# A change to a kernel

A Trainium2 kernel in raw Bass. Each change is traced through the code before it is run; then its result is given, and at the end why.

## The inputs

The reference program's inputs, by name, type and shape:

~~~text
x: float32 [8, 128, 256]
ctx_2048: float32 [8, 128, 256]
L0_attn_W_in: float32 [768, 256]
L0_attn_b_in: float32 [768]
L0_attn_W_out: float32 [256, 256]
L0_attn_b_out: float32 [256]
L0_xattn_W_fc: float32 [256, 256]
L0_xattn_b_fc: float32 [256]
L0_xattn_W_q: float32 [256, 256]
L0_xattn_b_q: float32 [256]
L0_xattn_W_k: float32 [256, 256]
L0_xattn_b_k: float32 [256]
L0_xattn_W_v: float32 [256, 256, 1, 1]
L0_xattn_b_v: float32 [256]
L0_ffn_gate_weight: float32 [64, 256]
L0_ffn_gate_up_weights: float32 [64, 256, 192]
L0_ffn_down_weights: float32 [64, 96, 256]
L1_attn_Wq: float32 [256, 256]
L1_attn_bq: float32 [256]
L1_attn_Wk: float32 [256, 256]
L1_attn_bk: float32 [256]
L1_attn_Wv: float32 [256, 256]
L1_attn_bv: float32 [256]
L1_attn_Wg: float32 [256, 256]
L1_attn_bg: float32 [256]
L1_attn_Wo: float32 [256, 256]
L1_attn_bo: float32 [256]
L1_xattn_Wq: float32 [512, 256]
L1_xattn_Wk: float32 [256, 64]
L1_xattn_Wv: float32 [256, 64]
L1_xattn_Wsk: float32 [256, 64]
L1_xattn_Wsv: float32 [256, 64]
L1_xattn_Wo: float32 [256, 256]
L1_ffn_router_weight: float32 [8, 256]
L1_ffn_gate_up_proj: float32 [8, 352, 256]
L1_ffn_down_proj: float32 [8, 256, 176]
L1_ffn_sh_gate_w: float32 [704, 256]
L1_ffn_sh_up_w: float32 [704, 256]
L1_ffn_sh_down_w: float32 [256, 704]
L1_ffn_shared_gate_w: float32 [1, 256]
~~~

## The kernel

This version passes the check below. Parts that the changes do not touch are left out, as marked.

~~~python
from contextlib import ExitStack
import numpy as np
import concourse.bass as bass
from concourse import mybir
F32 = mybir.dt.float32
F32R = mybir.dt.float32r
BF16 = mybir.dt.bfloat16
ALU = mybir.AluOpType
ACT = mybir.ActivationFunctionType
AX = mybir.AxisListType
P = 128
B = 8
# ... lines 13 to 31 left out
def build(nc, a, out):
    ctx = ExitStack()
    with ctx:
# ... lines 35 to 165 left out
        combine = {L: nc.dram_tensor(f"combine_{L}", [BLOCKS[L] * P // RUN[L], T], F32).ap() for L in "CF"}
        shared_row = nc.dram_tensor("shared_row", [1, T], F32).ap()
        ps = ctx.enter_context(nc.psum_tensor("ps", [P, 8, HALF], F32))
# ... lines 169 to 207 left out
        def at(n):
            return n if 0 <= n < B else None
# ... lines 210 to 216 left out
        def moe_loads(sp, L):
# ... lines 218 to 234 left out
            rows = combine[L][0:n_e * runs].rearrange("(k e) t -> k e t", e=n_e)
            sp.dma_start(rows[0], cT[0:n_e, :]).then_inc(S(f"{L}_out0"), 16)
            if L == "F":
                sp.dma_start(shared_row, cT[E1:E1 + 1, :]).then_inc(S("shared_out"), 16)
            for k in range(1, runs):
                sp.dma_start(rows[k], cT[0:n_e, :]).then_inc(S(f"{L}_out"), 16)
            sp.wait_ge(S(f"{L}_out0"), 16)
            for k in range(2, NW):
                per = P // RUN[L]
                at = k * per % n_e
                sp.dma_start(wbc[k][:, :], bc(combine[L][at:at + per], 1, RUN[L])).then_inc(S(f"m_t{k}"), 16)
# ... lines 246 to 272 left out
        def _(sp):
# ... lines 274 to 302 left out
            def maxima_rows(b, r):
                for n, (part, have) in enumerate(((mhi, "E_mhi"), (mlo, "E_mlo"))):
# ... lines 305 to 311 left out
            for t in range(B + 1):
                ep, es = at(t), at(t - 1)
# ... lines 314 to 345 left out
        def pe_self_cross(pe):
# ... lines 347 to 385 left out
            def scores(i):
# ... lines 387 to 391 left out
                if L == "A":
                    for r in range(4):
                        for n in range(2):
                            rows, out = bass.ds(64 * n, 64), 64 * (n ^ r % 2)
                            pe.matmul(ps[out:out + 64, r, :], ident16[rows, rows], bc(causal[r % 2][rows, :], 1, 4),
# ... lines 397 to 399 left out
                for c in range(C):
                    for r in range(4):
                        lo = slice(32 * r, 32 * r + 32)
                        mm = pe.matmul(ps[:, r, c * D:(c + 1) * D], qT[i % 2][lo, c, :], k2[i % 2][lo, c],
# ... lines 404 to 422 left out
            def values(i, u):
                pe.wait_ge(S("pc"), 4 * i + 2 * u + 2)
                if u == 0:
                    pe.wait_ge(S("v"), i + 1)
                    if i > 0:
                        pe.wait_ge(S("ot"), i)
                    if i >= B - 2:
                        pe.wait_ge(S("ref"), 2 * min(i + 3 - B, B))
                for c in range(C):
                    for m in range(4):
                        head, j = 8 * c + 4 * u + m, (m // 2) * 4 + 2 * c + m % 2
                        mm = pe.matmul(OB[32 * m:32 * m + 32, (2 * c + u) * P:(2 * c + u + 1) * P],
                                       v[i % 2][:, head * VW:(head + 1) * VW], pT[u][:, j * P:(j + 1) * P],
                                       start=True, stop=True, tile_position=(0, 32 * m))
                mm.then_inc(S("pv"), 1)
            def out_rows(i):
                pe.wait_ge(S("ot"), i + 1)
                pe.wait_ge(S("z"), i + 1)
                for k in range(4):
                    mm = pe.transpose(MB[:, k * P:(k + 1) * P], oT[:, 0, k * P:(k + 1) * P], ident[:, :])
                mm.then_inc(S("otr"), 1)
            def out_T(i):
                pe.wait_ge(S("an"), i + 1)
                for k in range(C):
                    mm = pe.transpose(MB[:, k * P:(k + 1) * P], an[:, k * P:(k + 1) * P], ident[:, :])
                mm.then_inc(S("A_atr"), 1)
            def out_project(i):
                pe.wait_ge(S("A_at"), i + 1)
                if i >= 2:
                    pe.wait_ge(S("xt"), i)
                pe_rows(pe, MB[:, D:2 * D], W["A", "wo"], aT).then_inc(S("y"), 1)
            def ref_rows(i):
                pe.wait_ge(S("an"), i + 1)
                pe.wait_ge(S("xt"), i)
                for k in range(C):
                    mm = pe.transpose(MB[:, D + k * P:D + (k + 1) * P], refT[i % 4][:, k, :], ident[:, :])
                mm.then_inc(S("y"), 1)
            def x_T(i):
                L, b = item(i)
                pe.wait_ge(S("xn"), i + 1)
                pe.wait_ge(S("an"), min(i + 3, 2 * B))
                pe.wait_ge(S("z"), min(i + 3, 2 * B + 1))
                pe.wait_ge(S("xt"), i + 1)
                for k in range(C):
                    mm = pe.transpose(MB[:, D + k * P:D + (k + 1) * P], X[:, b, k * P:(k + 1) * P], ident[:, :])
                mm.then_inc(S("xtr"), 1)
            loaded(pe, "A0")
            for t in range(2 * B + 5):
                (lc, _), (lp, _), (lv, _), (lo, _), (ly, _), (lx, _) = (item(t - n) for n in range(6))
                if lp:
                    project_keys(t - 1)
                if ly == "A":
                    out_project(t - 4)
                if ly == "B":
                    ref_rows(t - 4)
                if t == 2 * B + 3:
                    pe.wait_ge(S("pc"), 8 * B)
                    pe_gate_up(pe, "C", 0, 0, 0, (0,))
                if lo:
                    values(t - 3, 1)
                if lp:
                    project_values(t - 1)
                    project_queries(t - 1)
                if lc == "B":
                    sup_context(t)
                if t == 2 * B + 1:
                    pe.wait_ge(S("v"), 2 * B)
                    pe_keep_pace(pe, 5, 5)
                elif t == 2 * B + 2:
                    pe_keep_pace(pe, 5, 3)
                if lo:
                    out_rows(t - 3)
                if lv:
                    first_transposes(t - 2)
                if lp:
                    scores(t - 1)
                if lc == "B":
                    ref_context(t)
                if t == 2 * B + 1:
                    pe_keep_pace(pe, 6, 3)
                if lv:
                    second_transposes(t - 2, 0)
                if t == 2 * B + 2:
                    pe_keep_pace(pe, 5, 4)
                elif t == 2 * B + 4:
                    pe_gate_up(pe, "C", 0, 0, 0, (1,))
                    pe_keep_pace(pe, 6, 4)
                if lx:
                    x_T(t - 5)
                if lo == "A":
                    out_T(t - 3)
                if lv:
                    second_transposes(t - 2, 1)
                    values(t - 2, 0)
                if t == 2 * B + 1:
                    pe.wait_ge(S("sub"), 4 * B - 1)
                    pe_logits(pe, "B", range(4))
                elif t == 2 * B + 2:
                    pe_logits(pe, "B", (4,))
                elif t == 2 * B + 3:
                    pe_logits(pe, "B", (5,))
                elif t == 2 * B + 4:
                    pe_logits(pe, "B", (6,))
        LATE = {B + 1: (B - 4,), B + 2: (B - 3, B - 2), B + 3: (B - 1,)}
        def preset(k):
            return k % 3 == 0
        def presets(n):
            return sum(preset(m % STEPS) for m in range(n - 2))
        def pe_linear_cross(pe):
            def project(b):
                if b > 0:
                    pe.wait_ge(S("D_rb"), 2 * b)
                    pe.wait_ge(S("D_ra"), b)
                    pe.wait_ge(S("D_v"), b)
                for n, w in enumerate(("wqk", "wgv")):
                    pe.matmul(ps[:, n, :], ones96[:, :], brow[:, n * HALF:(n + 1) * HALF], start=True, stop=False)
                    for k in range(C):
                        mm = pe.matmul(ps[:, n, :], XT[:, k, tok(b)], W["D", w][:, k, :], start=False, stop=(k == C - 1))
                    mm.then_inc(S("D_qkps" if n == 0 else "D_gvps"), 1)
            def sums(b):
                u = b % 2
                pe.wait_ge(S("D_f"), b + 1)
                if b > 0:
                    pe.wait_ge(S("D_qf"), b)
                for c in range(C):
                    mm = pe.transpose(ps[:, 2, c * P:(c + 1) * P], f[u][:, c * P:(c + 1) * P], ident[:, :])
                mm.then_inc(S("D_qfps"), 1)
                pe.wait_ge(S("D_v"), b + 1)
                if b > 0:
                    pe.wait_ge(S("D_gm"), b)
                for n, rows in enumerate((P // 2, P)):
                    for c in range(C):
                        for r in range(2):
                            k0, v0 = D + c * P + r * 64, c * D + r * P
                            mm = pe.matmul(ps[64 * r:64 * r + 64, 3, (n * C + c) * P:(n * C + c + 1) * P],
                                           f[u][0:rows, k0:k0 + 64], v[u][0:rows, v0:v0 + P], start=True, stop=True,
                                           tile_position=(0, 64 * r), skip_group_check=True)
                mm.then_inc(S("D_gmps"), 1)
            def numerators(b):
                if b > 0:
                    pe.wait_ge(S("D_an"), b)
                if b < 2:
                    pe_keep_pace(pe, 5, 3)
                pe.wait_ge(S("D_qf"), b + 1)
                pe.wait_ge(S("D_gm"), b + 1)
                for c in range(C):
                    for n in range(2):
                        for r in range(2):
                            mm = pe.matmul(ps[64 * n:64 * n + 64, 4 + r, c * P:(c + 1) * P],
                                           qfT[64 * r:64 * r + 64, c, 64 * n:64 * n + 64], gm[64 * r:64 * r + 64, n, c, :],
                                           start=True, stop=True, tile_position=(64 * r, 64 * n), skip_group_check=True)
                mm.then_inc(S("D_num"), 1)
            def linear_out_T(b):
                pe.wait_ge(S("D_an"), b + 1)
                pe.wait_ge(S("D_at"), b) if b > 0 else None
                for k in range(C):
                    mm = pe.transpose(MB[:, k * P:(k + 1) * P], an[:, k * P:(k + 1) * P], ident[:, :])
                mm.then_inc(S("D_atr"), 1)
            def linear_project(b):
                pe.wait_ge(S("D_at"), b + 1)
                pe.wait_ge(S("z"), nb("D", b + 1))
                y_ = ps[:, 6, 0:D]
                pe.matmul(y_, ones96[:, :], brow[:, 2 * HALF:], start=True, stop=False)
                for k in range(C):
                    mm = pe.matmul(y_, aT[:, k, :], W["D", "wo"][:, k, :], start=False, stop=(k == C - 1))
                mm.then_inc(S("y"), 1)
            def linear_x_T(b):
                pe.wait_ge(S("xn"), nb("D", b + 1))
                pe.wait_ge(S("xt"), nb("D", b + 1))
                for k in range(C):
                    mm = pe.transpose(MB[:, D + k * P:D + (k + 1) * P], X[:, b, k * P:(k + 1) * P], ident[:, :])
                mm.then_inc(S("xtr"), 1)
            LAST = {0: ps[:, 5, :], 1: ps[:, 3, :]}
            def last_out_rows(r):
                pe.wait_ge(S("E_ot"), 2 * B - 1 + r)
                pe.wait_ge(S("E_exp"), B * STEPS)
                for j in range(G1):
# ... lines 600 to 619 left out
            def x_T(b):
                pe.wait_ge(S("xn"), nb("E", b + 1))
                for k in range(C):
                    mm = pe.transpose(MB[:, k * P:(k + 1) * P], X[:, b, k * P:(k + 1) * P], ident[:, :])
                mm.then_inc(S("xtr"), 1)
# ... lines 625 to 638 left out
            def keys_values(b):
# ... lines 640 to 647 left out
                for at_, lo, toks, wn, src in ((0, 0, early, "wv", XT), (0, 64, early, "wsv", CTXT),
                                               (64, 0, tok(b), "wsv", CTXT),
                                               (128, 0, late, "wv", XT), (128, 64, early, "wv", XT)):
                    rows = P if at_ == 64 else 64
                    for k in range(C):
                        mm = pe.matmul(PROJ[lo:lo + rows, D + at_:D + at_ + 64], src[:, k, toks], W["E", wn][:, k, :],
                                       start=(k == 0), stop=(k == C - 1), tile_position=(0, lo))
# ... lines 655 to 719 left out
                        mm = pe.matmul(bank[:, i * D:(i + 1) * D], k_[t][0:KM, 64:192], q_[0:KM, g0 + i, 0],
                                       start=False, stop=True, skip_group_check=True)
                else:
                    g = g0 + k % 3 - 1
                    if n < 3 or not preset(k):
                        pe.matmul(bank, ident16[:, :],
                                  bc(tmask[1][:, :].rearrange("p (n q) -> p n q", n=2), 2, 4), start=True, stop=False,
                                  skip_group_check=True)
                    for i in range(2):
                        mm = pe.matmul(bank[:, i * D:(i + 1) * D], k_[t][0:KM, (1 - i) * P:(2 - i) * P], q_[0:KM, g, 1],
                                       start=False, stop=True, skip_group_check=True)
                mm.then_inc(S("E_sts"), 1)
            def values(b, r):
                n0 = b * STEPS + 6 * r
                v_ = ring(b)[2]
                pe.wait_ge(S("E_exp"), n0 + 6)
                if b == 0 and r == 0:
                    pe.wait_ge(S("z"), nb("D", B + 1))
                else:
                    pe.wait_ge(S("E_ot"), 2 * b + r)
                for tile_ in range(3):
                    for i in range(4):
                        g, lo = 4 * r + i, 32 * i
                        if tile_ == 0:
                            p_ = PRING[(n0 + 3 * (i // 2)) % 8][:, (i % 2) * D:(i % 2 + 1) * D]
                        else:
                            p_ = PRING[(n0 + 3 * (i // 2) + 1 + i % 2) % 8][:, (tile_ - 1) * D:tile_ * D]
                        at_ = (tile_ * KV1 + g) * VW
                        mm = pe.matmul(OBK[lo:lo + VW, (tile_ > 0) * D:(tile_ > 0) * D + D], v_[:, at_:at_ + VW], p_,
                                       start=(tile_ < 2), stop=(tile_ != 1), tile_position=(0, lo),
                                       skip_group_check=True)
                mm.then_inc(S("E_pv"), 1)
            def out_rows(b, r):
                pe.wait_ge(S("E_ot"), 2 * b + r + 1)
                if r == 0:
                    pe.wait_ge(S("xt"), nb("E", b + 1))
                else:
                    pe.wait_ge(S("E_an"), 2 * b + 1)
                for j in range(G1):
                    mm = pe.transpose(MB[:, j * P:(j + 1) * P], oT[:, r, (j % 2 * 2 + j // 2) * P:(j % 2 * 2 + j // 2 + 1) * P], ident[:, :])
                mm.then_inc(S("E_otr"), 1)
            loaded(pe, "D")
            pe.wait_ge(S("xt"), nb("C", 5))
            pe.wait_ge(S("brow"), 2)
            for t in range(B + 1):
                if at(t - 2) is not None:
                    numerators(t - 2)
                if at(t - 5) is not None:
                    linear_x_T(t - 5)
                if at(t - 3) is not None:
                    linear_out_T(t - 3)
                if at(t) is not None:
                    project(t)
                else:
                    loaded(pe, "E")
                    queries(0)
                if t == 0:
                    pe_expert_x_T(pe, 1)
                elif t == 1:
                    pe.wait_ge(S("xt"), nb("D", 1))
                if at(t - 1) is not None:
                    sums(t - 1)
                if t == B:
                    keys_values(0)
                if at(t - 3) is not None:
                    linear_project(t - 3)
            for t in range(B + 1, 2 * B + 2):
                dn, do, dx = at(t - 2), at(t - 3), LATE.get(t, ())
                ep, es, ev, ef, el = (at(t - B - n) for n in range(5))
                for k in range(STEPS):
                    if k == 0 and dn is not None:
                        numerators(dn)
                    if k % 3 == 0 and k // 3 < len(dx):
                        linear_x_T(dx[k // 3])
                    if k == 0 and do is not None:
                        linear_out_T(do)
                    if es is not None:
                        scores(es, k)
                    if k == 4 and ef is not None:
                        out_rows(ef, 0)
                    if k == 4 and ep is not None:
                        keys_values(ep)
                    if k == 6 and ef is not None:
                        out_rows(ef, 1)
                    if k == 7 and es is not None:
                        maxima_T(es, 0)
                    if ev is not None:
                        scores_T(ev, k)
                    if k == 0 and ev is not None:
                        maxima_T(ev, 1)
                    if k == 1 and ef is not None:
                        values(ef, 1)
                    if k == 1 and el is not None:
                        x_T(el)
                    if k == 1 and ep is not None:
                        queries(ep)
                    if k == 2 and do is not None:
                        linear_project(do)
                    if k == 8 and ef is not None:
                        out_T(ef)
                    if k == 8 and ev is not None:
                        values(ev, 0)
                    if k == 9 and ef is not None:
                        out_project(ef)
                    if k == 10 and t == 2 * B + 1:
                        pe.wait_ge(S("E_mhi"), 2 * B)
                        pe.wait_ge(S("E_mlo"), 2 * B)
                        pe.wait_ge(S("E_red"), B * STEPS)
# ... lines 828 to 831 left out
            values(B - 1, 1)
            x_T(B - 2)
# ... lines 834 to 841 left out
            x_T(B - 1)
# ... lines 843 to 850 left out
        def pe_combine_T(pe, L, h):
            w, cm = RW[L], ROUTE[L]["cm"]
            pe.wait_ge(S(f"{L}_cm"), (2 if L == "E" else 1) * (h + 1))
            for b in range(4):
                at = (4 * h + b) * w
                mm = pe.transpose(ps[0:w, 2 + h, b * P:(b + 1) * P], cm[:, at:at + w], ident[:, :])
# ... lines 857 to 887 left out
        def pe_moe(pe, L):
# ... lines 889 to 891 left out
            def down(x, u, t):
# ... lines 893 to 895 left out
                for m in range(C):
                    for i, (w, x_) in enumerate(((wh, ah), (wl, ah), (wh, al))):
# ... lines 898 to 933 left out
            for b in range(B):
                if b % 4 == 0:
                    pe.wait_ge(S("m_yt"), (L == "F") * 2 * C + b // 2 + 2)
                for c in range(C):
                    at = (b % 2) * D + c * P
                    mm = pe.transpose(ps[:, 4 + b // 2, at:at + P], ysb[c][:, b * P:(b + 1) * P], ident[:, :])
# ... lines 940 to 957 left out
        def act_self_cross(act):
# ... lines 959 to 972 left out
                                   bias=W["B", "bfc"][:, c:c + 1]).then_inc(S(which), 1)
            def queries(i):
                L, b = item(i)
                act.wait_ge(S("qps"), i + 1)
                if i == 0:
                    loaded(act, "A1")
                if i >= 2:
                    act.wait_ge(S("sps"), i - 1)
                for c in range(C):
                    act.activation(qT[i % 2][:, c, :], PT[0][:, c * P:(c + 1) * P], ACT.Identity,
                                   bias=W[L, "bq"][:, c:c + 1]).then_inc(S("q"), 1)
            def keys(i):
                L, b = item(i)
                act.wait_ge(S("kps"), i + 1)
                if i >= 2:
                    act.wait_ge(S("sps"), i - 1)
                if i % B == 0:
                    act.wait_ge(S("bk2"), 2 * (i // B) + 2)
                for c in range(C):
                    for n in range(2):
                        act.activation(k2[i % 2][:, c, n, :], PT[0][:, D + c * P:D + (c + 1) * P], ACT.Identity,
                                       bias=bk2[i // B][:, c, n:n + 1], scale=hmask[:, n:n + 1]).then_inc(S("kb"), 1)
            def exps(i, u):
                act.wait_ge(S("sub"), 2 * i + u + 1)
                act.activation(e[u][:, :], e[u][:, :], ACT.Exp, scale=0.25).then_inc(S("exp"), 1)
            def copies(i, u, h):
                if i > 0:
                    act.wait_ge(S("pv"), 2 * i - 1 + u)
                act.wait_ge(S("tr"), 4 * i + ((2, 1), (3, 4))[u][h])
                act.activation(pT[u][:, h * HALF:(h + 1) * HALF], PT[h], ACT.Copy).then_inc(S("pc"), 1)
            def outputs(i):
                act.wait_ge(S("pv"), 2 * i + 2)
                if i > 0:
                    act.wait_ge(S("otr"), i)
                act.activation(oT[:, 0, :], OB, ACT.Copy).then_inc(S("ot"), 1)
            def out_T(i):
                act.wait_ge(S("A_atr"), i + 1)
                if i > 0:
                    act.wait_ge(S("y"), i)
                act.activation(aT[:, :, :].rearrange("p c q -> p (c q)"), MB[:, 0:D], ACT.Copy).then_inc(S("A_at"), 1)
            loaded(act, "A0")
            for t in range(2 * B + 5):
                (lc, _), (lp, _), (lv, _), (lo, _), _, (lx, bx) = (item(t - n) for n in range(6))
                if lo:
                    copies(t - 3, 1, 1)
                if lp:
                    keys(t - 1)
                if lo:
                    outputs(t - 3)
                if lv:
                    exps(t - 2, 0)
                if lp:
                    queries(t - 1)
                if lc == "B":
                    if t == B:
                        loaded(act, "B")
                    context(t, "sup")
                if lv:
                    exps(t - 2, 1)
                    copies(t - 2, 0, 0)
                    copies(t - 2, 0, 1)
                if lc == "B":
                    context(t, "ref")
                if lv:
                    copies(t - 2, 1, 0)
                if lo == "A":
                    out_T(t - 3)
                if t == 2 * B + 4:
                    act_exponentials(act, "B", 0)
                if lx:
                    act_x(act, lx, bx, MB[:, D:2 * D])
                if lx == "B":
                    act_high_tokens(act, "B", bx)
        def act_linear_cross(act):
            scale = float(1.0 / np.sqrt(np.float32(DH1)))
            def gates(b):
                act.wait_ge(S("D_gvps"), b + 1)
                if b >= 2:
                    act.wait_ge(S("D_div"), 3 * (b - 2) + 3)
                    act.wait_ge(S("D_gmps"), b - 1)
                act.activation(eg[b % 2][:, :], ps[:, 1, 0:D], ACT.Tanh, scale=0.5).then_inc(S("D_eg"), 1)
                act.activation(v3[b % 2], ps[:, 1, D:2 * D].rearrange("p (h w) -> p h w", w=DH0), ACT.Copy)\
                   .then_inc(S("D_v"), 1)
            def exponentials(b):
                act.wait_ge(S("D_rr"), b + 1)
                if b > 0:
                    act.wait_ge(S("D_f"), b)
                act.activation(rn[:, :], rr[:, :], ACT.Relu, scale=-1.0).then_inc(S("D_rn"), 1)
                act.wait_ge(S("D_rn"), b + 1)
                act.activation(re[:, :], rn[:, :], ACT.Exp, scale=-1.0).then_inc(S("D_re"), 1)
            def features(b):
                act.wait_ge(S("D_qfps"), b + 1)
                if b > 0:
                    act.wait_ge(S("D_num"), b)
                act.activation(qfT[:, :, :].rearrange("p c q -> p (c q)"), ps[:, 2, 0:D], ACT.Copy)\
                   .then_inc(S("D_qf"), 1)
            def linear_out_T(b):
                act.wait_ge(S("D_atr"), b + 1)
                if b > 0:
                    act.wait_ge(S("y"), nb("D", b))
                act.activation(aT[:, :, :].rearrange("p c q -> p (c q)"), MB[:, 0:D], ACT.Copy)\
                   .then_inc(S("D_at"), 1)
            def linear_x(b):
                act.wait_ge(S("xtr"), nb("D", b + 1))
                act.activation(XT[:, :, tok(b)], MB[:, D:2 * D].rearrange("p (c q) -> p c q", c=C), ACT.Copy)\
                   .then_inc(S("xt"), 1)
# ... lines 1079 to 1096 left out
                act.wait_ge(S("E_vps"), b + 1)
                if b > 0:
                    act.wait_ge(S("E_k0st"), b * 48)
                    act.wait_ge(S("E_k1st"), b * 48)
                act.activation(kh[:, :], PROJ[0:64, 0:2 * P], ACT.Copy).then_inc(S("E_kh"), 1)
            def values_copy(b):
                act.wait_ge(S("E_vps"), b + 1)
                act.wait_ge(S("E_vone"), 6)
                if b >= 3:
                    act.wait_ge(S("E_pv"), 2 * (b - 3) + 2)
                act.activation(ring(b)[2][:, :].rearrange("p (h w) -> p h w", w=VW)[:, :, 0:DH1],
                               PROJ[:, D:D + 192].rearrange("p (h w) -> p h w", w=DH1), ACT.Copy)\
                   .then_inc(S("E_v"), 1)
            def masks(b, g):
                act.wait_ge(S("E_q1st"), b * 96 + 96)
                if b == 2:
                    act.wait_ge(S("y"), nb("D", B))
                act.activation(ring(b)[0][0:96, 4 + g].rearrange("p h q -> p (h q)"),
                               qst[1][0:96, :], ACT.Copy, scale=gmask[:, g:g + 1]).then_inc(S("E_qma"), 1)
            def high_maxima(b, r):
                act.wait_ge(S("E_mps"), 2 * b + r + 1)
                if b > 0:
                    act.wait_ge(S(f"E_m{r}st"), 32 * b)
                act.activation(mhi[r][:, :], PROJ[0:16, 0:P], ACT.Copy).then_inc(S("E_mhi"), 1)
            def exps(b, k):
                n = b * STEPS + k
                act.wait_ge(S("E_sts"), n + 1)
                if n >= 8:
                    act.wait_ge(S("E_pv"), (n - 8) // 6 + 1)
                act.activation(PRING[n % 8], TRING[n % 3], ACT.Exp, scale=scale).then_inc(S("E_exp"), 1)
                if preset(k) and n + 3 < B * STEPS:
                    act.wait_ge(S("E_exp"), n + 1)
                    if k % 3 == 0:
                        mask, bank = bc(tmask[0][:, :], 1, 8), TRING[0].rearrange("p (h q) -> p h q", h=8)
                    else:
                        mask = bc(tmask[1][:, :].rearrange("p (n q) -> p n q", n=2), 2, 4)
                        bank = TRING[k % 3].rearrange("p (n h q) -> p n h q", n=2, h=4)
                    act.activation(bank, mask, ACT.Copy).then_inc(S("E_preset"), 1)
            def outputs(b, r):
                act.wait_ge(S("E_pv"), 2 * b + r + 1)
                if b > 0:
                    act.wait_ge(S("E_otr"), 2 * b - 1 + r)
                act.activation(oT[:, r, :].rearrange("p (x h q) -> p h x q", x=4, h=2),
                               OBK.rearrange("p (h x q) -> p h x q", x=4, h=2), ACT.Copy).then_inc(S("E_ot"), 1)
            loaded(act, "D")
            for t in range(B + 1):
                if at(t - 3) is not None:
                    linear_out_T(t - 3)
                if at(t - 5) is not None:
                    linear_x(t - 5)
                if at(t) is not None:
                    gates(t)
                else:
                    loaded(act, "E")
                    high_queries(0)
                if t == 0:
                    act_expert_x(act, 1)
                if at(t - 1) is not None:
                    features(t - 1)
                if at(t) is not None:
                    exponentials(t)
            high_keys(0)
            values_copy(0)
            for t in range(B + 1, 2 * B + 2):
                do, dx = at(t - 3), LATE.get(t, ())
                ep, es, ev, ef, el = (at(t - B - n) for n in range(5))
                for k in range(STEPS):
                    if k == 0 and do is not None:
                        linear_out_T(do)
                    if k % 3 == 0 and k // 3 < len(dx):
                        linear_x(dx[k // 3])
                    if k == 0 and ev is not None:
                        high_maxima(ev, 1)
                    if ev is not None:
                        exps(ev, k)
                    if k == 1 and el is not None:
                        act_x(act, "E", el, MB)
                    if k == 1 and ef is not None:
                        outputs(ef, 1)
                    if k == 1 and ep is not None:
                        high_queries(ep)
                    if k in (1, 2) and es is not None:
                        if es == 0:
                            masks(es, k - 1)
                        masks(es, k + 1)
                    if k == 3 and ep is not None:
                        high_keys(ep)
                    if k == 4 and ep is not None:
                        values_copy(ep)
                    if k == 5 and es is not None:
                        high_maxima(es, 0)
                    if k == 6 and ef is not None:
                        out_T(ef)
                    if k == 8 and ev is not None:
                        outputs(ev, 0)
                    if k >= 10 and ep is not None:
                        masks(ep, k - 10)
                    if k >= 8 and t == 2 * B + 1:
                        act.wait_ge(S("E_sts"), (B - 1) * STEPS)
                        act_high_tokens(act, "E", k - 8)
            outputs(B - 1, 1)
            act_x(act, "E", B - 2, MB)
# ... lines 1199 to 1274 left out
        def dve_self_cross(dve):
# ... lines 1276 to 1292 left out
            def values(i):
                L, b = item(i)
                src = PT[1][:, 0:D].rearrange("p (h w) -> p h w", w=DH0)
                dve.wait_ge(S("vps"), i + 1)
                if i == 0:
                    loaded(dve, "A1")
                    dve.wait_ge(S("v_one"), 4)
                if i >= 2:
                    dve.wait_ge(S("pv"), 2 * i - 2)
                if L == "A":
                    dve.tensor_tensor(v3[i % 2], src, W[L, "bv"].rearrange("p (h w) -> p h w", w=DH0), ALU.add)\
                       .then_inc(S("v"), 1)
                else:
                    dve.tensor_copy(v3[i % 2], src).then_inc(S("v"), 1)
# ... lines 1307 to 1339 left out
            for t in range(2 * B + 5):
                _, (lp, _), (ls, _), (lo, _), (ly, _), (lx, _) = (item(t - n) for n in range(6))
# ... lines 1342 to 1347 left out
                if lp:
                    values(t - 1)
# ... lines 1350 to 1353 left out
                if lx:
                    normalized(t - 5)
                if lo:
# ... lines 1357 to 1370 left out
        def dve_linear_cross(dve):
# ... lines 1372 to 1394 left out
            def linear_out(b):
                dve.wait_ge(S("D_num"), b + 1)
                num = ps[:, 4:6, 0:D].rearrange("p r (m w) -> p r m w", w=VW)
                two = [x[:, :].rearrange("p (r m w) -> p r m w", r=2, w=DH0) for x in (r2, an)]
                den2 = den[:, :].rearrange("p (r m) -> p r m", r=2)
                dve.tensor_scalar(den2, num[:, :, :, DH0], 1e-6, 2.0, ALU.add, ALU.mult).then_inc(S("D_div"), 1)
                dve.wait_ge(S("D_div"), 3 * b + 1)
                dve.reciprocal(dinv[:, :], den[:, :]).then_inc(S("D_div"), 1)
                dve.wait_ge(S("D_div"), 3 * b + 2)
                dve.wait_ge(S("D_eg"), b + 1)
                dve.scalar_tensor_tensor(r2[:, :].rearrange("p (h w) -> p h w", w=DH0),
                                         eg[b % 2][:, :].rearrange("p (h w) -> p h w", w=DH0), 1.0,
                                         bc(dinv[:, :], 2, DH0), ALU.add, ALU.mult).then_inc(S("D_div"), 1)
                dve.wait_ge(S("D_div"), 3 * b + 3)
                if b > 0:
                    dve.wait_ge(S("D_atr"), b)
                dve.tensor_tensor(two[1], num[:, :, :, 0:DH0], two[0], ALU.mult).then_inc(S("D_an"), 1)
# ... lines 1412 to 1445 left out
                dve.tensor_tensor(ring(b)[0][0:96, g:g + 2].rearrange("p g h q -> p g (h q)"),
                                  bc(qst[0][0:96, :], 1, 2), bc(gmask[:, g:g + 2], 2, HALF),
                                  ALU.mult).then_inc(S("E_qm"), 1)
            def reduce(b, k):
                n, g0 = b * STEPS + k, 2 * (k // 3)
                dve.wait_ge(S("E_sps"), n + 1)
                if b >= 2 and k % 6 == 0:
                    dve.wait_ge(S("E_mps"), 2 * (b - 2) + k // 6 + 1)
                m4 = mcol[b % 2][:, :].rearrange("p (g h o) -> p g h o", g=KV1, h=2)
                if k % 3 == 0:
                    for i in range(4):
                        s_ = SRING[n % 2][:, i * P:(i + 1) * P]
                        top_ = dve.tensor_tensor_reduce(s_, s_, smask[0][:, :], 1.0, float(LOWEST), ALU.add, ALU.max,
                                                        accum_out=m4[:, g0 + i // 2, 0, i % 2:i % 2 + 1])
                    top_.then_inc(S("E_red"), 1)
                else:
                    for o in range(2):
                        s_ = SRING[n % 2][:, o * D:(o + 1) * D]
                        top_ = dve.tensor_tensor_reduce(s_, s_, smask[1][:, :], 1.0, float(LOWEST), ALU.add, ALU.max,
                                                        accum_out=m4[:, g0 + k % 3 - 1, 1, o:o + 1])
                    top_.then_inc(S("E_red"), 1)
            def low_maxima(b, r):
                dve.wait_ge(S("E_mhi"), 2 * b + r + 1)
                if b > 0:
                    dve.wait_ge(S(f"E_m{r}st"), 32 * b)
                dve.tensor_tensor(mlo[r][:, :], PROJ[0:16, 0:P], mhi[r][:, :].bitcast(F32), ALU.subtract)\
                    .then_inc(S("E_mlo"), 1)
            def normalize(b, r):
                dve.wait_ge(S("E_otr"), 2 * b + r + 1)
                o = (MB if b < B - 1 else ps[:, 5 - 2 * r, :]).rearrange("p (j g w) -> p j g w", j=G1, w=VW)
                dve.reciprocal(rden[:, r, :].rearrange("p (j g) -> p j g", j=G1), o[:, :, :, DH1])\
                    .then_inc(S("rden"), 1)
                dve.wait_ge(S("rden"), 2 * B + 2 * b + r + 1)
                if r == 0 and b > 0:
                    dve.wait_ge(S("E_atr"), b)
                a4 = an[:, r * P:(r + 1) * P].rearrange("p (g j w) -> p j g w", g=4, w=DH1)
                dve.tensor_tensor(a4, o[:, :, :, 0:DH1],
                                  bc(rden[:, r, :].rearrange("p (j g) -> p j g", j=G1), 3, DH1), ALU.mult)\
                    .then_inc(S("E_an"), 1)
            loaded(dve, "D")
            for t in range(B + 1):
                if at(t - 1) is not None:
                    linear_features(t - 1)
                if at(t - 4) is not None:
                    linear_residual(t - 4)
                if at(t - 2) is not None:
                    linear_out(t - 2)
                if at(t) is not None:
                    rotary(t)
                else:
                    loaded(dve, "E")
                    low_queries(0)
                if at(t - 1) is not None:
                    linear_masks(t - 1)
                if at(t - 4) is not None:
                    normalized("D", t - 4)
            low_keys(0)
            masks(0, 0)
            for t in range(B + 1, 2 * B + 2):
                dn, do = at(t - 2), at(t - 3)
                ep, es, ev, ef, el = (at(t - B - n) for n in range(5))
                if t == B + 1:
                    linear_residual(t - 4)
                for k in range(STEPS):
                    if es is not None:
                        reduce(es, k)
                    if k == 1 and dn is not None:
                        linear_out(dn)
                    if k == 0 and ev is not None:
                        low_maxima(ev, 1)
                    if k == 0 and el is not None:
                        normalized("E", el)
                    if k == 1 and t == B + 1:
                        normalized("D", t - 4)
                    if k == 1 and es is not None:
                        masks(es, 2)
                    if k == 2 and ep is not None:
                        low_queries(ep)
                    if k == 4 and ef is not None:
                        normalize(ef, 0)
                    if k == 4 and do is not None:
                        linear_residual(do)
                    if k == 4 and ep is not None:
                        low_keys(ep)
                    if k == 6 and ef is not None:
                        normalize(ef, 1)
                    if k == 7 and ep is not None:
                        masks(ep, 0)
                    if k == 8 and es is not None:
                        low_maxima(es, 0)
                    if k == 8 and do is not None:
                        normalized("D", do)
                    if k == 9 and ef is not None:
                        residual(ef)
            choose = Router(dve, "E")
            normalize(B - 1, 0)
            normalized("E", B - 2)
            choose.maxima(0)
            normalize(B - 1, 1)
# ... lines 1545 to 1765 left out
        def pool_split(pool, L, x, u, k, j):
            pool.wait_ge(S(f"m_w{k}"), nm(L, 4, j * 16 + 16))
            settle(pool)
            for h, (lo, hi) in enumerate(((0, 4 * P), (4 * P, WCOLS))):
# ... lines 1770 to 1773 left out
                pool.tensor_copy(wh[u][:, lo:hi], wraw[k][:, lo:hi]).then_inc(S("m_wh"), 1)
                pool.wait_ge(S("m_wh"), nm(L, 2, x * 2 + h + 1))
                pool.tensor_tensor(wl[u][:, lo:hi], wraw[k][:, lo:hi], wh[u][:, lo:hi].bitcast(F32),
# ... lines 1777 to 1806 left out
def constants():
# ... lines 1808 to 1820 left out
    rows = np.concatenate([window(early, early, 32), window(early, early, 64)], 1)
    c["smask0_bf16"] = bf16(np.concatenate([rows] * 2))
    rows = np.concatenate([window(late, turned, 32), window(late, every, 64)], 1)
    c["smask1_bf16"] = bf16(np.concatenate([rows] * 2))
# ... lines 1825 to 1842 left out
    rows = []
    for row in (-slope[:, None] * pos, slope[:, None] + 0 * pos):
# ... lines 1845 to 1847 left out
        rows += [high, row - high]
    c["E_qrow"] = np.stack(rows)
# ... lines 1850 to 1853 left out
def kernel(**inputs):
# ... lines 1855 to 1865 left out
    def in_turn(layer, w, at):
        head, (e, u), tail = w.shape[:at], w.shape[at:at + 2], w.shape[at + 2:]
        w = np.swapaxes(w.reshape(head + (e, u // RUN[layer], RUN[layer]) + tail), at, at + 1)
# ... lines 1869 to 1922 left out
~~~

## The check

Each version is built for the chip and then run in the instruction-level simulator with its race detector on. The run must end, and the outputs must be finite and agree with the reference within bounds. A version can fail by a data race, a semaphore race, a deadlock, NaN or inf, wrong values, a read of memory that it has not written, or a refusal by the build. The simulator fills memory that was never written with NaN and refuses most reads of bytes that still belong to an earlier tile. The race detector takes semaphore waits and drains, with what follows from them, as order. Queue order serves between TensorE's matmuls and transposes, except in the row-tile case below; on another engine it does not order a compute instruction's write after an earlier compute instruction's read, whatever the distance. It also counts as data races, when nothing orders them, two engines on one PSUM bank and 32-partition quadrant, reads included; two matmuls from different row tiles of one tiling mode into one bank and quadrant; and two Pool instructions in which different Q7 cores both read or both write the same 16 partitions, the cores being counted from each operand's start partition. A wait on an engine's compute instruction covers its earlier compute instructions. Most reads of SBUF or PSUM bytes last written under another tensor's name are refused, padding included.

## Change 1, to the kernel above

~~~diff
--- before.py
+++ after.py
@@ -469,6 +469,8 @@
             loaded(pe, "A0")
             for t in range(2 * B + 5):
                 (lc, _), (lp, _), (lv, _), (lo, _), (ly, _), (lx, _) = (item(t - n) for n in range(6))
+                if lo:
+                    values(t - 3, 1)
                 if lp:
                     project_keys(t - 1)
                 if ly == "A":
@@ -478,8 +480,6 @@
                 if t == 2 * B + 3:
                     pe.wait_ge(S("pc"), 8 * B)
                     pe_gate_up(pe, "C", 0, 0, 0, (0,))
-                if lo:
-                    values(t - 3, 1)
                 if lp:
                     project_values(t - 1)
                     project_queries(t - 1)
@@ -507,12 +507,13 @@
                 elif t == 2 * B + 4:
                     pe_gate_up(pe, "C", 0, 0, 0, (1,))
                     pe_keep_pace(pe, 6, 4)
-                if lx:
-                    x_T(t - 5)
                 if lo == "A":
                     out_T(t - 3)
                 if lv:
                     second_transposes(t - 2, 1)
+                if lx:
+                    x_T(t - 5)
+                if lv:
                     values(t - 2, 0)
                 if t == 2 * B + 1:
                     pe.wait_ge(S("sub"), 4 * B - 1)
@@ -1015,10 +1016,9 @@
                 (lc, _), (lp, _), (lv, _), (lo, _), _, (lx, bx) = (item(t - n) for n in range(6))
                 if lo:
                     copies(t - 3, 1, 1)
+                    outputs(t - 3)
                 if lp:
                     keys(t - 1)
-                if lo:
-                    outputs(t - 3)
                 if lv:
                     exps(t - 2, 0)
                 if lp:
~~~

### Trace

1. The diff by hunk.
   - PE loop, first hunk: `values(t - 3, 1)` moves ahead of `project_keys(t - 1)`, `out_project(t - 4)` and `ref_rows(t - 4)`. It touches OB, pT[1], `pc` and `pv`.
   - Second hunk: its old place, after the `pe_gate_up` of t = 2B+3, is removed.
   - Third hunk: `x_T(t - 5)` moves behind `out_T(t - 3)` and `second_transposes(t - 2, 1)`. It touches MB[:, D:2D], `xn`, `an`, `z`, `xt` and `xtr`.
   - ACT loop: `outputs(t - 3)` moves ahead of `keys(t - 1)`. It touches OB, oT, `pv`, `otr` and `ot`.

2. Can the early `values(t - 3, 1)` deadlock? With i = t-3 it waits `pc` >= 4i+4. The fourth copy of item i is `copies(t - 3, 1, 1)`, ACT's first work in trip t. That copy waits `pv` >= 2i and `tr` >= 4i+4. For t = 3 the values are pc 4 and tr 4; for t = 10 they are pc 32, pv 14 and tr 32. The `pv` comes from `values(i, 0)` and the `tr` from the transposes, both in PE trip t-1. ACT's tail of trip t-1 needs `A_atr` and `xtr`, also from PE trip t-1. No cycle shows here.

3. Does the early `values` lose a guard for its neighbours? `project_values(t - 1)` writes PT[1], which `copies(t - 3, 1, 1)` reads; the `pc` wait still stands ahead of it. The body of `project_keys` is left out, but it now runs behind one more wait, not one fewer. At t = 2B+3, `item(2B)` is past the last item, so `values` and `pe_gate_up` do not meet.

4. ACT `outputs(i)` waits `pv` >= 2i+2, now posted at the head of PE trip t, and `otr` >= i, from `out_rows(i - 1)` in trip t-1. `keys` waits `kps`, from `project_keys` right after `values` on PE. Producers and consumers keep a matching order. `values(t - 2, 0)`, which writes OB again, waits `ot` >= t-2, so that read is finished by then. This hunk closes.

5. Now `x_T(t - 5)`. MB is cut as [0:D] and [D:2D], and `out_rows` fills four 128-column blocks of it. With fp32 and 512 columns this is one 2 KiB bank; `MB if b < B - 1 else ps[:, 5 - 2 * r, :]` agrees with that shape. Both `out_T` (columns 0:D) and `x_T` (columns D:2D) therefore write one bank, on all partitions.

6. Who reads the bank between them? ACT `out_T(t - 3)` waits `A_atr` >= t-2, then reads `MB[:, 0:D]` into aT and increments `A_at`. In the old order PE issued `x_T` and then `out_T`. The Trainium skill's tensor engine page states that matmuls complete in program order, so `A_atr` covered both writes before ACT read. In the new order `A_atr` is posted before `x_T`, and `x_T` writes afterwards.

7. Does any wait in `x_T` cover that ACT read? Take t = 5, i = 0, `lo` = item 2 of layer A. The waits are:
   - `xn` >= 1, the normalization of item 0;
   - `an` >= 3, DVE's attention output of item 2;
   - `z` >= 3, a residual counter that has reached item 1 if one count comes first;
   - `xt` >= 1, below any `act_x` of this trip.

   None is `A_at`. At t = 10, i = 5, they are xn 6, an 8, z 8 and xt 6, and again none is `A_at`.

8. Could `second_transposes(t - 2, 1)`, whose body is left out, close it through ACT's order? ACT's trip runs `exps(t - 2, 1)`, the two u = 0 copies, `copies(t - 2, 1, 0)`, then `out_T(t - 3)`, then `act_x`. A wait on `exp` or on those `pc` values covers only work ahead of ACT's `out_T`. After it ACT posts `A_at`, and then `xt`, which itself needs this `x_T`. The printed wait on `A_at` is in `out_project(t - 3)`, in trip t+1.

9. So for t = 5 to 10 PE writes MB[:, D:2D] while ACT may read MB[:, 0:D], unordered. Do disjoint columns save it? The skill's PSUM page says they do not: TensorE writing and ScalarE reading one bank and quadrant collide whichever columns are used. For `lo` = B there is no `out_T`, so those trips are free of this pair.

10. Does the move add a cycle? `second_transposes` needs ACT and DVE work of the trip, and ACT needs `xtr` only at `act_x`, at the trip's end. No cycle shows. The moved `values` and `outputs` close. The remaining fault is the MB bank shared by PE's `x_T` and ACT's `out_T`, first at t = 5, with no printed wait between them. The forecast is a PSUM bank race.

Verdict before the run: it fails with a data race (chance of passing: 5 in 100).

### Result

The version failed with a data race.

~~~text
PsumBankConflict: PSUM bank conflict (core 0): Activation READ(ps) and the earlier PE WRITE(ps) both use PSUM bank 7, partitions 0-31, and nothing orders them: the earlier instruction is PE instruction #266 and engine Activation is only synchronized with PE instructions through #260.
Prior Instruction I-1195 :  PE Matmult out=[dt.float32@ps_set+3968:[[4096, 128], [1, 128]]] in=[dt.float32@c_ident_set:[[128, 128], [1, 128]], dt.float32@c_x_rows_set+128:[[2048, 128], [1, 128]]] start_tensor_calc=True stop_tensor_calc=True is_transpose=True tile_size=(128, 128) tile_position=(0, 0)  update:S[xtr]++1
Current Instruction I-5126 : ACT Activation wait:S[y]>=2 out=[dt.float32@aT_set:[[256, 128], [1, 256]]] in=[dt.float32@ps_set+3584:[[4096, 128], [1, 256]], 0, 1, 0] func=ActivationFunctionType.Copy  update:S[A_at]++1
~~~

## Trying a fix

Step 7 found this at t = 5. PE #266 is `x_T(0)`, k = 1: 3968 = 7·512 + 384, update `xtr`. Activation with `y` >= 2 is `out_T(2)`, reading from 3584, ordered only through PE #260. `x_T` must wait for that read's `A_at`.

~~~diff
--- before.py
+++ after.py
@@ -462,4 +462,5 @@
                 pe.wait_ge(S("xn"), i + 1)
                 pe.wait_ge(S("an"), min(i + 3, 2 * B))
+                pe.wait_ge(S("A_at"), min(i + 3, B))
                 pe.wait_ge(S("z"), min(i + 3, 2 * B + 1))
                 pe.wait_ge(S("xt"), i + 1)
~~~

At t = i+5, ACT `out_T(i + 2)` makes `A_at` i+3; only B items of A exist, hence the cap. It needs `A_atr` i+3 and `y` i+2, both issued earlier by PE, and earlier ACT copies whose transposes precede `x_T`, so no cycle shows. PE's `out_T` keeps `z` through `out_rows`. Left-out DVE and context bodies could still hide a conflict from the earlier `values` and `outputs`. Chance of passing: 88 in 100.

The patched version passed the check.

The run confirms that waiting for `A_at` ends the bank conflict and adds no deadlock in the simulator (the patched version was not run on a chip). The patch cures the fault and keeps all moved lines. It gives up the overlap of `x_T`, and the PE work queued behind it, with ACT's `out_T`. For i >= 6 the capped wait adds no new order. The same wait at the `x_T(t - 5)` call would also do. That the copies' transposes all precede `x_T` rests on left-out bodies.

## Why change 1 failed

The rule that decides it comes from the check, and the Trainium skill's PSUM page agrees: two engines on one bank and quadrant conflict even at disjoint columns. Before the change, PE issued `x_T(t - 5)` ahead of `out_T(t - 3)`, so ACT's wait for `A_atr` covered both. A chip would be harmed whenever the two overlap: that page measures a TensorE write against a ScalarE read raising `PSUM_COLLISION`, with mostly wrong reads (not run here).

The trace in hindsight. The forecast before the first run was right, and for the real cause: steps 6 and 7 decided it, and step 9 named t = 5 as the first trip.

Step 2 is false at "The `pv` comes from `values(i, 0)`". That call raises `pv` to 2i+1; the value 2i is reached by `values(i - 1, 1)`. Both run in PE trip t-1, so the step's conclusion stands.

Step 8 reasoned about `second_transposes`, whose body is left out, and step 7 about producers of `an` and `z` that are left out. The message settles both doubts, since nothing orders the pair. Step 10's no-cycle finding was not fully tested by a run that stopped at the race. The patched version, which keeps the moved lines and adds one wait, ran to its end, which bears the finding out.

To carry over. When a PE write is moved past a semaphore increment that a read or write on another engine waits for, check whether that increment was also ordering the moved write before that access to the same PSUM bank and quadrant, even if the columns are disjoint.
